# A change to a kernel

A Trainium2 kernel in raw Bass for eight cores. Each change is traced through the code before it is run; then its result is given, and at the end why.

## The inputs

From the reference program:

~~~python
kernel_name = 'mk_prb_d1_jaxref_r8_a3f553'
~~~

The reference program's inputs, by name, type and shape, before any split over the cores:

~~~text
L0_attn_hidden_states: float32 [2, 2048, 128]
L0_attn_Wqkv: float32 [128, 384]
L0_attn_bqkv: float32 [384]
L0_attn_Wout: float32 [128, 128]
L0_attn_bout: float32 [128]
L0_ffn_Wqkv: float32 [6, 128, 3072]
L0_ffn_q_scale: float32 [6, 64]
L0_ffn_k_scale: float32 [6, 64]
L0_ffn_Wo: float32 [6, 1024, 128]
L0_ffn_ln_g: float32 [6, 128]
L0_ffn_ln_b: float32 [6, 128]
L0_ffn_W1: float32 [6, 128, 682]
L0_ffn_b1: float32 [6, 682]
L0_ffn_W2: float32 [6, 341, 128]
L0_ffn_b2: float32 [6, 128]
~~~

## The kernel

This version passes the check below. Parts that the changes do not touch are left out, as marked.

~~~python
import math
from collections import namedtuple
from contextlib import ExitStack
import numpy as np
import concourse.bass as bass
from concourse import mybir
P = 128
BATCH, SEQ, D = 2, 2048, 128
DEPTH, HEADS, DH = 6, 16, 64
INNER = HEADS * DH
WIN = 32
WINS = P // WIN
# ... lines 13 to 16 left out
FROWS = [P, P, FF - 2 * P]
NH, NDH, NM = 16, 8, 64
NL = SEQ // NM
PINV_ITERS = 6
PAIRS = NH // 2
# ... lines 22 to 32 left out
BT = SEQ // P
LN_TILES = BT + LOCAL
CHUNK = 4 * P
CHUNKS = SEQ // CHUNK
# ... lines 37 to 44 left out
C_IDENT = C_ROT + 4 * LOCAL * DH
C_DECAY = C_IDENT + P
C_EARLIER = C_DECAY + 1
C_HEAD = C_EARLIER + 1
C_PAIR = C_HEAD + NH
C_MASK = C_PAIR + 2 * NDH
# ... lines 51 to 65 left out
    half = np.arange(0, DH, 2, dtype=np.float32)
# ... lines 67 to 92 left out
def after(eng, sem, n):
    if n >= 0:
        eng.wait_ge(sem, n + 1)
def run_steps(step, n_units, lag, unit, lead=0):
    for s in range(-lead, n_units + lag):
        step(lambda k: unit(s - k) if 0 <= s - k < n_units else None)
# ... lines 99 to 101 left out
def plain_unit(g):
# ... lines 103 to 105 left out
def program(nc, hid, slab, a_wqkv, a_bqkv, a_wout, a_bout, wqkv, q_scale, k_scale, wo, ln_g, ln_b, w1, b1, w2, b2,
# ... lines 107 to 109 left out
    ALU, ACT, AX = mybir.AluOpType, mybir.ActivationFunctionType, mybir.AxisListType
    ctx = ExitStack()
    with ctx:
        def sb(name, shape, dt=fp32, scope=ctx):
            return scope.enter_context(nc.sbuf_tensor(name, shape, dt))
        def sem(name):
            return ctx.enter_context(nc.semaphore(name))
        psum = ctx.enter_context(nc.psum_tensor("psum", [P, 8 * 512], fp32))
        bank = [psum[:, i * 512:(i + 1) * 512] for i in range(8)]
        xa = sb("xa", [P, LOCAL * P + 1])
        att = sb("att", [P, SLAB_TILES, D])
        consts = sb("consts", [P, C_MASK])
        rot = consts[:, C_ROT:C_IDENT].rearrange("p (k t d) -> p k t d", k=4, t=LOCAL)
        ident = consts[:, C_IDENT:C_IDENT + P]
        decay = consts[:, C_DECAY:C_DECAY + 1]
        earlier = consts[:, C_EARLIER:C_EARLIER + 1]
        identb = sb("identb", [P, P], bf16)
# ... lines 127 to 162 left out
        klb = sb("klb", [P, NH, NM])
        yb, yT = sb("yb", [P, P]), sb("yT", [P, P])
        yw = sb("yw", [P, PAIRS, D])
        parity = sb("parity", [P, 2])
        wout2 = sb("wout2", [P, 2, D])
        awout = sb("awout", [P, D])
        with ExitStack() as ny:
            xb = sb("xb", [P, SEQ], scope=ny)
            xq = sb("xq", [P, SLAB], scope=ny)
            xl = sb("xl", [P, NM], scope=ny)
            a_land, a_in = sem("a_land"), sem("a_in")
            aw = sb("aw", [P, 3 * D], scope=ny)
            ab = sb("ab", [P, 3], scope=ny)
# ... lines 176 to 182 stand in the diff
            qlb_hi, qlb_lo = sb("qlb_hi", [P, NH, NM], part, scope=ny), sb("qlb_lo", [P, NH, NM], part, scope=ny)
            zb = sb("zb", [P, PAIRS, 2 * NDH], scope=ny)
            qscale = 1.0 / math.sqrt(NDH)
            a_bias, a_lp, a_ql, a_klo = (sem(n) for n in ("a_bias", "a_lp", "a_ql", "a_klo"))
            a_k_mm, a_kT, a_v_mm, a_vT, a_vtr, a_v = (sem(n) for n in ("a_k_mm", "a_kT", "a_v_mm", "a_vT", "a_vtr", "a_v"))
            a_q, a_qT = sem("a_q"), sem("a_qT")
            Q_PARTS = [slice(i, min(i + CHUNK, SLAB)) for i in range(0, SLAB, CHUNK)]
            with ExitStack() as scope:
                xtok = sb("xtok", [P, LN_TILES, D], scope=scope)
                stats = sb("stats0", [P, LN_TILES, 6], scope=scope)
# ... lines 193 to 198 left out
                x_first, x_zero, s_newton = sem("x_first"), sem("x_zero"), sem("s_newton")
                with nc.Block() as block:
                    @block.sync
                    def _(sp):
                        src = hid.rearrange("(n p) d -> p n d", p=P)
                        sp.dma_start(xtok[:, 0:8, :], src[:, 0:8, :]).then_inc(x_first, 16)
                        sp.dma_start(xtok[:, 8:BT, :], src[:, 8:BT, :]).then_inc(x_in, 16)
                        sp.dma_start(xtok[:, BT:, :], slab.rearrange("(n p) d -> p n d", p=P)).then_inc(x_in, 16)
                        sp.dma_start(consts[:, :], const[:, 0:C_MASK]).then_inc(c_in, 16)
                        sp.dma_start(mask32[:, :], const[:, C_MASK:]).then_inc(m_in, 16)
# ... lines 209 to 230 left out
                        load_w1(sp, 0)
                        load_wo(sp, 0)
                        load_w2(sp, 0)
                        sp.wait_ge(a_in, 64)
                    @block.gpsimd
                    def _(pool):
# ... lines 237 to 242 stand in the diff
                            nc.gpsimd.tensor_tensor(kT_lo[:, c], kT[:, n % 2, :], kT_hi[:, c], ALU.subtract).then_inc(a_klo, 1)
                        pool.wait_ge(a_in, 64)
                        pool.wait_ge(s_init, 3)
                        nc.gpsimd.tensor_tensor(att[:, :, :], att[:, :, :], about[:, :].unsqueeze(1).broadcast_to([P, SLAB_TILES, D]),
                                                ALU.add).then_inc(a_bias, 1)
                    @block.vector
                    def _(dve):
                        mean, var, diff, r, sq = (small[:, k, :] for k in (0, 1, 2, 4, 5))
                        def moments(n):
# ... lines 252 to 256 left out
                            nc.vector.tensor_tensor(mean[:, b], stats[:, b, 1], stats[:, b, 4], ALU.add).then_inc(s_stat, 1)
                            nc.vector.tensor_tensor(diff[:, b], stats[:, b, 1], stats[:, b, 4], ALU.subtract).then_inc(s_stat, 1)
                            nc.vector.tensor_tensor(var[:, b], stats[:, b, 2], stats[:, b, 5], ALU.add).then_inc(s_stat, 1)
                            dve.wait_ge(s_stat, done + 3)
                            nc.vector.tensor_scalar(mean[:, b], mean[:, b], 0.5, None, ALU.mult).then_inc(s_stat, 1)
                            nc.vector.tensor_tensor(diff[:, b], diff[:, b], diff[:, b], ALU.mult).then_inc(s_stat, 1)
                            nc.vector.tensor_scalar(var[:, b], var[:, b], 1.0 / D, EPS, ALU.mult, ALU.add).then_inc(s_stat, 1)
                            dve.wait_ge(s_stat, done + 6)
                            nc.vector.scalar_tensor_tensor(out=var[:, b], in0=diff[:, b], scalar=0.25, in1=var[:, b], op0=ALU.mult,
                                                           op1=ALU.add).then_inc(s_stat, 1)
                        def normalise(n):
# ... lines 268 to 270 left out
                            nc.vector.tensor_tensor(sq[:, b], r[:, b], r[:, b], ALU.mult).then_inc(s_newton, 1)
                            dve.wait_ge(s_newton, 3 * n + 1)
                            nc.vector.scalar_tensor_tensor(out=sq[:, b], in0=sq[:, b], scalar=-0.5, in1=var[:, b], op0=ALU.mult,
                                                           op1=ALU.mult).then_inc(s_newton, 1)
# ... lines 275 to 315 left out
                    def _(act):
                        nc.scalar.preload_act_table_set("natural_log_exp_and_others")
                        for n, (first, end) in enumerate(BATCHES):
# ... lines 319 to 322 left out
                            nc.scalar.activation(small[:, 4, b], small[:, 3, b], ACT.Exp, scale=-0.5).then_inc(s_ln, 1)
                        def put(n):
# ... lines 325 to 327 left out
                            if first < BT:
                                nc.scalar.copy(xb[:, first * P:(first + count) * P], src).then_inc(s_put, 1)
# ... lines 330 to 335 left out
                            nc.scalar.copy(xq[:, q_at:q_at + count * P - skip], src[:, skip:]).then_inc(s_put, 1)
                        act.wait_ge(a_in, 64)
                        def step(at):
                            u = at(0)
                            if u:
                                after(act, a_k_mm, u.g)
                                after(act, a_klo, u.g - 2)
                                nc.scalar.activation(kT[:, u.slot, :], bank[2 + u.slot][:, :], ACT.Identity, bias=ab[:, 1:2])
                                nc.scalar.activation(kT_hi[:, u.n * CHUNK:(u.n + 1) * CHUNK], bank[2 + u.slot][:, :], ACT.Identity,
                                                     bias=ab[:, 1:2]).then_inc(a_kT, 1)
                                after(act, a_v_mm, u.g)
                                after(act, a_vtr, u.g - 2)
                                nc.scalar.activation(vTc[:, u.slot, :], bank[4 + u.slot][:, :], ACT.Identity,
                                                     bias=ab[:, 2:3]).then_inc(a_vT, 1)
# ... lines 350 to 356 stand in the diff
                            step(lambda k: plain_unit(n - 1 - k) if 0 <= n - 1 - k < CHUNKS else None)
                        act.wait_ge(a_land, 2)
                        for k, c in enumerate(Q_PARTS):
                            after(act, a_q, k)
                            nc.scalar.activation(qTa[:, c], bank[k][:, 0:c.stop - c.start], ACT.Identity, scale=qscale, bias=ab[:, 0:1])\
                                .then_inc(a_qT, 1)
                    @block.tensor
                    def _(pe):
                        pe.wait_ge(c_in, 16)
                        def step(at):
                            u = at(0)
                            if u:
                                x = xb[:, u.n * CHUNK:(u.n + 1) * CHUNK]
                                after(pe, s_put, u.n)
                                after(pe, a_kT, u.g - 2)
                                nc.tensor.matmul(bank[2 + u.slot][:, :], aw[:, D:2 * D], x, start=True, stop=True).then_inc(a_k_mm, 1)
                                after(pe, a_vT, u.g - 2)
                                nc.tensor.matmul(bank[4 + u.slot][:, :], aw[:, 2 * D:3 * D], x, start=True, stop=True).then_inc(a_v_mm, 1)
                            u = at(1)
                            if u:
                                after(pe, a_vT, u.g)
                                after(pe, a_v, u.g - 2)
                                for j in range(4):
                                    last = nc.tensor.transpose(bank[6 + u.slot][:, j * P:(j + 1) * P], vTc[:, u.slot, j * P:(j + 1) * P], ident)
                                last.then_inc(a_vtr, 1)
                        for n, (first, count) in enumerate(GROUPS):
# ... lines 383 to 389 left out
                            if n == len(GROUPS) - 1:
# ... lines 391 to 393 left out
                                for k in range(2):
                                    nc.tensor.matmul(bank[2 + 2 * k][:, 0:NM], aw[:, k * D:(k + 1) * D], xl[:, :], start=True, stop=True)\
                                        .then_inc(a_lp, 1)
                            step(lambda k: plain_unit(n - 1 - k) if 0 <= n - 1 - k < CHUNKS else None)
                        pe.wait_ge(s_put, len(GROUPS))
                        for k, c in enumerate(Q_PARTS):
                            nc.tensor.matmul(bank[k][:, 0:c.stop - c.start], aw[:, 0:D], xq[:, c], start=True, stop=True).then_inc(a_q, 1)
            GR, PER = 4, PAIRS // 4
            x2 = sb("x2", [P, GR, PER, NM], scope=ny)
            e2 = sb("e2", [P, PAIRS, NM], scope=ny)
# ... lines 404 to 437 stand in the diff
                            nc.vector.tensor_reduce(m2[:, :], s2, AX.X, ALU.max).then_inc(c_x, 1)
                            dve.wait_ge(c_x, 2)
                            nc.vector.tensor_tensor(e2[:, :, :], s2, m2[:, :].unsqueeze(2).broadcast_to([P, PAIRS, NM]),
                                                    ALU.subtract).then_inc(c_x, 1)
                        def landmarks_norm():
                            dve.wait_ge(c_x, 4)
                            nc.vector.tensor_reduce(d2[:, :], e2[:, :, :], AX.X, ALU.add).then_inc(c_x, 1)
                            dve.wait_ge(c_x, 5)
                            nc.vector.reciprocal(m2[:, :], d2[:, :]).then_inc(c_x, 1)
# ... lines 447 to 583 stand in the diff
                i_v, i_kv, i_kvt, i_kvT, i_t1, i_a, i_t2, i_b, i_t3, i_vn = (
                    sem(n) for n in ("i_v", "i_kv", "i_kvt", "i_kvT", "i_t1", "i_a", "i_t2", "i_b", "i_t3", "i_vn"))
                y_mm_a = sem("y_mm_a")
                with nc.Block() as block:
                    def lane(b):
                        return bank[b][:, 0:PER * NM].rearrange("p (j c) -> p j c", j=PER)
                    def product(out_bank, left_T, right, g):
                        for j in range(PER):
                            for h in range(2):
                                last = nc.tensor.matmul(out_bank[rows(h), j * NM:(j + 1) * NM], left_T[rows(h), g, j, :],
# ... lines 594 to 596 left out
                    def _(pe):
# ... lines 598 to 603 left out
                        for it in range(PINV_ITERS):
                            n = GR * it
                            v = viT if it else x2T
                            for g in range(GR):
                                after(pe, i_v, n + g)
                                product(bank[2 * g], v, x2, g).then_inc(i_kv, 1)
                                product(bank[2 * g + 1], x2, v, g).then_inc(i_kvt, 1)
                            for g in range(GR):
                                after(pe, i_kvT, n + g)
                                after(pe, i_t1, n + g)
                                product(bank[2 * g], kvT, ti, g).then_inc(i_a, 1)
                            for g in range(GR):
                                after(pe, i_t2, n + g)
                                product(bank[2 * g], kvT, ti, g).then_inc(i_b, 1)
                            for g in range(GR):
# ... lines 619 to 624 stand in the diff
                                                        viT[rows(h), m // PER, m % PER, :], zb[rows(h), m, :], start=True, stop=True)
                        last.then_inc(y_mm_a, 1)
                    @block.sync
                    def _(sp):
                        for i in range(STAGES, PIECES):
                            load_wqkv(sp, 0, i)
                    @block.gpsimd
                    def _(pool):
                        for i in range(PIECES):
                            c = slice(i * PIECE, (i + 1) * PIECE)
# ... lines 635 to 637 left out
                            nc.gpsimd.tensor_tensor(wqkv_lo[:, 0, c], stage[:, i % STAGES, :], wqkv_hi[:, 0, c], ALU.subtract).then_inc(w_low, 1)
                        pool.wait_ge(p_in, 16 * N_LOADS)
                        for k in range(4):
                            make_table(0, k)
                        for a in range(2):
# ... lines 643 to 648 stand in the diff
                                for g in range(GR):
                                    after(dve, ready, n + g)
                                    if k == 0:
# ... lines 652 to 657 stand in the diff
                    def _(act):
                        for g in range(GR):
                            after(act, c_xT, g)
                            nc.scalar.copy(x2T[:, g, :, :], lane(2 * g)).then_inc(i_v, 1)
                        for it in range(PINV_ITERS):
                            n = GR * it
# ... lines 664 to 669 stand in the diff
        with ExitStack() as scope:
            def buf(name, shape, dt=fp32):
                return sb(name, shape, dt, scope)
            xs_hi, xs_lo = buf("xs_hi", [P, 2, P], part), buf("xs_lo", [P, 2, P], part)
            sq = buf("sq", [P, 2 * UW])
# ... lines 675 to 698 left out
            d_s, d_max, d_sub, d_e, d_sum, d_rd, d_n, d_tr, d_pT, d_o, d_add = (sem(n) for n in (
# ... lines 700 to 739 left out
            with nc.Block() as block:
                @block.sync
                def _(sp):
                    def step(at):
# ... lines 744 to 777 left out
                def _(pool):
# ... lines 779 to 829 left out
                    def step(at):
                        run(q_normal, at(1))
                        run(k_sine, at(1))
                        run(k_normal, at(1))
                        run(low_and_tables, at(0))
                        run(q_sine, at(0))
                        run(x_low, first_half(at(-1)))
                        run(p_normal, at(2))
# ... lines 838 to 841 left out
                def _(act):
                    def gelu(u):
                        after(act, f2_gate, u.n)
                        after(act, f2_h, u.n - 1)
                        for k in range(FK):
                            last = nc.scalar.activation(ge[0:FROWS[k], k, :], bX[0:FROWS[k], k * P:(k + 1) * P], ACT.Gelu,
                                                        bias=par[0:FROWS[k], u.layer, B_GATE + k:B_GATE + k + 1])
# ... lines 849 to 870 left out
                    def exponent(u):
                        after(act, sub_done, u.g)
                        nc.scalar.activation(e[:, u.half, :, :], e[:, u.half, :, :], ACT.Exp).then_inc(e_ready, 1)
# ... lines 874 to 943 left out
                    def step(at):
                        run(gelu, tile(at(8)))
                        run(w_high_part, at(0))
                        run(k_halo, at(1))
                        run(q_square, at(0))
                        run(exponent, at(2))
                        run(k_square, at(0))
                        run(x_high, first_half(at(-1)))
                        run(q_copy, at(1))
                        run(xn_copy, tile(at(7)))
                        run(p_copy, at(3))
                        run(k_copy, at(1))
                        run(ffn_root, tile(at(6)))
                        run(o_copy, at(4))
                        run(qk_root, at(0))
                        run(v_copy, at(0))
# ... lines 960 to 970 left out
                def _(dve):
# ... lines 972 to 990 left out
                    def maximum(u):
                        after(dve, s_mm, u.g)
                        after(dve, sub_done, u.g - 2)
                        nc.vector.tensor_reduce(sm[:, u.half, :], s_view, AX.X, ALU.max).then_inc(max_done, 1)
# ... lines 995 to 1012 left out
                    def subtract(u):
# ... lines 1014 to 1125 left out
                    def step(at):
                        run(maximum, at(2))
                        run(hidden, tile(at(8)))
                        run(ffn_moments, tile(at(6)))
                        run(ffn_aggregate, tile(at(6)))
                        run(subtract, at(2))
                        run(ffn_normal, tile(at(7)))
                        run(ffn_variance, tile(at(6)))
                        run(ffn_add, tile(at(8)))
                        run(q_rotate, at(0))
                        run(squares, at(0))
                        run(denominators, at(2))
                        run(attention_add, tile(at(5)))
                        run(reciprocals, at(2))
                        run(guard, at(0))
                        run(k_rotate, at(0))
                        newton(at(0), tile(at(6)))
# ... lines 1143 to 1159 left out
                def _(pe):
# ... lines 1161 to 1186 left out
                    def scores(u):
                        after(pe, qb_ready, u.g)
                        after(pe, kb_ready, u.g)
                        after(pe, sub_done, u.g - 1)
                        nc.tensor.matmul(bS[:, :], identb[:, :], mask[:, 0 if u.t == HALO_TILES else 1, :], start=True, stop=True)
                        for c in range(UP):
                            for w in range(WINS):
                                i = ((c // 2 * 2 + w // 2) * 2 + c % 2) * 2 * WIN
                                for a in range(2):
                                    at_row = (w % 2 * 2 + a) * WIN
                                    last = nc.tensor.matmul(
                                        bS[at_row:at_row + WIN, i:i + 2 * WIN], qb[rows(a), c, w * WIN:(w + 1) * WIN],
                                        kb[rows(a), u.half, c, w * WIN:w * WIN + 2 * WIN], start=False, stop=True, skip_group_check=True)
                        last.then_inc(s_mm, 1)
# ... lines 1201 to 1248 left out
                    def weighted(u):
# ... lines 1250 to 1257 left out
                        by_pair = bO[:, :].rearrange("p (a x w q) -> p a x w q", a=2, x=2, w=WINS)
# ... lines 1259 to 1316 left out
                    def step(at):
                        run(k_turn, at(2))
                        run(v_project, at(1))
                        run(gate, tile(at(8)))
                        run(scores, at(2))
                        run(value, tile(at(8)))
                        run(x_turn, tile(at(6)))
                        run(k_project, at(0))
                        run(q_project, at(0))
                        run(ffn_out, tile(at(8)))
                        run(p_turn, at(3))
                        run(xn_turn, tile(at(7)))
                        run(q_turn, at(1))
                        run(weighted, at(4))
                        run(project_out, at(5))
# ... lines 1332 to 1358 left out
    for core in range(CORES):
        batch, end = x[core // PER_BATCH], ENDS[core % PER_BATCH]
        start = end - SLAB - HALO_TILES * P
        before = np.zeros((max(-start, 0), D), x.dtype)
# ... lines 1363 to 1371 left out
    for core in range(CORES):
# ... lines 1373 to 1376 left out
~~~

## The check

Each version is built for the chip and then run in the instruction-level simulator with its race detector on. The run must end, and the outputs must be finite and agree with the reference within bounds. A version can fail by a data race, a semaphore race, a deadlock, NaN or inf, wrong values, a read of memory that it has not written, or a refusal by the build. The simulator fills memory that was never written with NaN and refuses most reads of bytes that still belong to an earlier tile.

## Change 1, to the kernel above

~~~diff
--- before.py
+++ after.py
@@ -176,7 +176,7 @@
             about = sb("about", [P, D], scope=ny)
             kT = sb("kT_a", [P, 2, CHUNK], scope=ny)
             kT_hi, kT_lo = sb("kT_hi", [P, SEQ], part, scope=ny), sb("kT_lo", [P, SEQ], part, scope=ny)
-            vt = sb("vt_a", [P, BT, D], scope=ny)
+            vt = sb("vt_a", [P, BT, PAIRS, 32], scope=ny)
             vTc = sb("vTc", [P, 2, CHUNK], scope=ny)
             ql, kl = sb("ql", [P, NM], scope=ny), sb("kl", [P, NM], scope=ny)
             qlb = sb("qlb", [P, NH, NM], scope=ny)
@@ -237,6 +237,7 @@
                         nc.gpsimd.memset(xa[64:P, 0:1], 0.0).then_inc(x_zero, 1)
                         pool.wait_ge(x_zero, 1)
                         nc.gpsimd.memset(par[:, :, :], 0.0).then_inc(f_par, 1)
+                        nc.gpsimd.memset(vt[:, :, :, 2 * NDH:], 1.0)
                         for n in range(CHUNKS):
                             after(pool, a_kT, n)
                             c = slice(n * CHUNK, (n + 1) * CHUNK)
@@ -350,7 +351,8 @@
                             u = at(1)
                             if u:
                                 after(act, a_vtr, u.g)
-                                nc.scalar.copy(vt[:, u.n * 4:u.n * 4 + 4, :], bank[6 + u.slot][:, :].rearrange("p (a c) -> p a c", a=4))\
+                                nc.scalar.copy(vt[:, u.n * 4:u.n * 4 + 4, :, 0:2 * NDH],
+                                               bank[6 + u.slot][:, :].rearrange("p (a n d) -> p a n d", a=4, n=PAIRS))\
                                     .then_inc(a_v, 1)
                         for n in range(len(GROUPS)):
                             put(n)
@@ -404,34 +406,58 @@
             m2, d2 = sb("m2", [P, PAIRS], scope=ny), sb("d2", [P, PAIRS], scope=ny)
             idc = sb("idc", [P, 3, NM], scope=ny)
             c_s, c_x = sem("c_s"), sem("c_x")
+            nmz = sb("nmz", [P, CHUNKS, 2, P], bf16, scope=ny)
+            negative = nmz[:, :, :, :].rearrange("p c s (g z) -> p g s c z", z=32)[:, :, :, :, 0]
+            zall = sb("zall", [P, CHUNKS, PAIRS, 32], scope=ny)
+            zm, rz, fz = sb("zm", [P, PAIRS], scope=ny), sb("rz", [P, PAIRS], scope=ny), sb("fz", [P, CHUNKS, PAIRS], scope=ny)
+            zsum = sb("zsum", [P, PAIRS, 2 * NDH + 1], scope=ny)
+            z_w, z_f, z_done = sem("z_w"), sem("z_f"), sem("z_done")
             with ExitStack() as inner:
-                p3 = sb("p3", [P, 2, SEQ], scope=inner)
-                p3T = sb("p3T", [P, 2, CHUNK], scope=inner)
-                nmx, nm2 = sb("nmx", [P, 2], scope=inner), sb("nm2", [P, 2, 2], scope=inner)
-                sum3, sum1, rsum3 = (sb("sum3", [P, 2, 2], scope=inner), sb("sum1", [P, 2], scope=inner),
-                                     sb("rsum3", [P, 2], scope=inner))
-                s3 = [psum[:, 0:SEQ // 2], psum[:, SEQ // 2:SEQ]]
-                zT = sb("zT", [P, 2, P], scope=inner)
+                ones, zero = sb("ones", [P, P], bf16, scope=inner), sb("zero", [P, P], bf16, scope=inner)
+                nT = sb("nT", [P, 2, 2 * P], bf16, scope=inner)
+                eT = sb("eT", [P, 2, 2, CHUNK], scope=inner)
+                zs = sb("zs", [P, 2 * P], scope=inner)
                 pick = sb("pick", [P, 2, 2 * NDH], scope=inner)
-                b_s, b_half, b_max, b_e, b_sum, b_rs, b_z, b_tr, b_u, b_zT, b_ztr, b_pick = (
-                    sem(n) for n in ("b_s", "b_half", "b_max", "b_e", "b_sum", "b_rs", "b_z", "b_tr", "b_u", "b_zT", "b_ztr", "b_pick"))
-                b_pT_act, b_pT_dve = sem("b_pT_act"), sem("b_pT_dve")
+                b_pick, b_parity = sem("b_pick"), sem("b_parity")
+                r_s, r_max, n_zero, n_tr, n_row = (sem(n) for n in ("r_s", "r_max", "n_zero", "n_tr", "n_row"))
+                t_s, t_e, t_z, z_c, z_tr, z_s = (sem(n) for n in ("t_s", "t_e", "t_z", "z_c", "z_tr", "z_s"))
+                ROUNDS = 4 * CHUNKS
+                def unit_of(k):
+                    n = k // 2
+                    return n // 4, n % 4 // 2, 2 * (n % 2) + k % 2
+                def row_bank(k):
+                    return bank[(0, 1, 3, 4, 5, 6)[k]] if k < 6 else bank[k % 2]
+                def z_bank(c):
+                    return bank[2 if c % 2 else 7]
                 with nc.Block() as block:
                     @block.gpsimd
                     def _(pool):
+                        nc.gpsimd.memset(nmz[:, :, :, :], 0.0)
+                        nc.gpsimd.memset(zero[:, :], 0.0)
+                        nc.gpsimd.memset(ones[:, :], 1.0).then_inc(n_zero, 1)
+                        pool.wait_ge(n_zero, 1)
                         for k, v in enumerate((7.0, 15.0, 13.0)):
                             for h in range(2):
                                 last = nc.gpsimd.tensor_scalar(idc[rows(h), k, :], ident[rows(h), rows(h)], v, None, ALU.mult)
                         last.then_inc(c_x, 1)
+                        pool.wait_ge(c_x, 1)
+                        nc.gpsimd.tensor_tensor(klb[:, :, :], kl[:, :].unsqueeze(1).broadcast_to([P, NH, NM]),
+                                                consts[:, C_HEAD:C_HEAD + NH].unsqueeze(2).broadcast_to([P, NH, NM]), ALU.mult)
                     @block.vector
                     def _(dve):
-                        s2 = bank[7][:, 0:PAIRS * NM].rearrange("p (n m) -> p n m", m=NM)
-                        nc.vector.tensor_reduce(pick[:, :, :], ident.rearrange("p (g a c) -> p a c g", g=4, a=2), AX.X, ALU.add)\
-                            .then_inc(b_pick, 1)
-                        dve.wait_ge(b_pick, 1)
-                        nc.vector.tensor_reduce(parity[:, :], pick[:, :, :], AX.X, ALU.add)
-                        nc.vector.tensor_tensor(klb[:, :, :], kl[:, :].unsqueeze(1).broadcast_to([P, NH, NM]),
-                                                consts[:, C_HEAD:C_HEAD + NH].unsqueeze(2).broadcast_to([P, NH, NM]), ALU.mult)
+                        s2 = bank[2][:, 0:PAIRS * NM].rearrange("p (n m) -> p n m", m=NM)
+                        def maximum(k):
+                            c, s, g = unit_of(k)
+                            after(dve, r_s, k)
+                            nc.vector.tensor_reduce(nmz[:, c, s, 32 * g:32 * g + 1], row_bank(k)[:, :], AX.X, ALU.max, negate=True)\
+                                .then_inc(r_max, 1)
+                        def row_copy(c):
+                            after(dve, n_tr, c)
+                            nc.vector.tensor_copy(nT[:, c % 2, :], z_bank(c)[:, 2 * P:4 * P]).then_inc(n_row, 1)
+                        def z_copy(c):
+                            after(dve, t_z, 4 * c + 3)
+                            after(dve, z_tr, c - 1)
+                            nc.vector.tensor_copy(zs[:, :], z_bank(c)[:, 0:2 * P]).then_inc(z_c, 1)
                         def landmarks_max():
                             dve.wait_ge(c_x, 1)
                             dve.wait_ge(c_s, 1)
@@ -447,137 +473,132 @@
                             dve.wait_ge(c_x, 6)
                             nc.vector.tensor_tensor(x2[:, :, :, :].rearrange("p g j c -> p (g j) c"), e2[:, :, :],
                                                     m2[:, :].unsqueeze(2).broadcast_to([P, PAIRS, NM]), ALU.mult).then_inc(c_x, 1)
-                        def step(at):
-                            u = at(0)
-                            if u:
-                                after(dve, b_max, u.g - 2)
-                                for h in range(2):
-                                    after(dve, b_s, 2 * u.g + h)
-                                    nc.vector.tensor_reduce(nm2[:, u.slot, h:h + 1], s3[h], AX.X, ALU.max, negate=True).then_inc(b_half, 1)
-                                after(dve, b_half, 2 * u.g + 1)
-                                after(dve, b_e, 2 * (u.g - 2) + 1)
-                                nc.vector.tensor_tensor(nmx[:, u.slot:u.slot + 1], nm2[:, u.slot, 0:1], nm2[:, u.slot, 1:2],
-                                                        ALU.min).then_inc(b_max, 1)
-                                if u.g == 0:
-                                    landmarks_max()
-                                if u.g == 1:
-                                    landmarks_norm()
-                            u = at(1)
-                            if u:
-                                after(dve, b_tr, 4 * u.g + 3)
-                                after(dve, b_u, 4 * u.g + 1)
-                                nc.vector.tensor_copy(p3T[:, 1, :], bank[5][:, :]).then_inc(b_pT_dve, 1)
-                                after(dve, b_u, 4 * u.g + 3)
-                                after(dve, b_ztr, u.g - 2)
-                                nc.vector.tensor_copy(zT[:, u.slot, :], bank[6][:, 0:P]).then_inc(b_zT, 1)
-                            u = at(2)
-                            if u:
-                                after(dve, b_rs, u.g)
-                                after(dve, b_ztr, u.g)
-                                nc.vector.scalar_tensor_tensor(
-                                    out=zb[:, u.n, :], in0=bank[7][:, 0:2 * NDH],
-                                    scalar=rsum3[:, u.slot:u.slot + 1], in1=consts[:, C_PAIR:C_MASK], op0=ALU.mult,
-                                    op1=ALU.mult).then_inc(b_z, 1)
-                            u = at(0)
-                            if u:
-                                after(dve, b_e, 2 * u.g + 1)
-                                after(dve, b_rs, u.g - 2)
-                                nc.vector.tensor_tensor(sum1[:, u.slot:u.slot + 1], sum3[:, u.slot, 0:1], sum3[:, u.slot, 1:2], ALU.add)\
-                                    .then_inc(b_sum, 1)
-                                after(dve, b_sum, u.g)
-                                after(dve, b_z, u.g - 2)
-                                nc.vector.reciprocal(rsum3[:, u.slot:u.slot + 1], sum1[:, u.slot:u.slot + 1]).then_inc(b_rs, 1)
-                        run_steps(step, PAIRS, 2, plain_unit)
+                        dve.wait_ge(n_zero, 1)
+                        for k in range(8):
+                            maximum(k)
+                        row_copy(0)
+                        maximum(8)
+                        maximum(9)
+                        landmarks_max()
+                        for h in range(ROUNDS):
+                            if h % 4 == 3 and h // 4 + 1 < CHUNKS:
+                                row_copy(h // 4 + 1)
+                            for k in (2 * h + 10, 2 * h + 11):
+                                if k < 2 * ROUNDS:
+                                    maximum(k)
+                            if h % 4 == 0 and h >= 4:
+                                z_copy(h // 4 - 1)
+                            if h == 1:
+                                landmarks_norm()
+                            if h == 2:
+                                nc.vector.tensor_reduce(pick[:, :, :], ident.rearrange("p (g a c) -> p a c g", g=4, a=2), AX.X, ALU.add)\
+                                    .then_inc(b_pick, 1)
+                                dve.wait_ge(b_pick, 1)
+                                nc.vector.tensor_reduce(parity[:, :], pick[:, :, :], AX.X, ALU.add)
+                        z_copy(CHUNKS - 1)
                     @block.scalar
                     def _(act):
-                        def step(at):
-                            u = at(1)
-                            if u:
-                                for j in range(3):
-                                    after(act, b_tr, 4 * u.g + j)
-                                    after(act, b_u, 4 * u.g + j - 2)
-                                    nc.scalar.copy(p3T[:, j % 2, :], bank[4 + j % 2][:, :]).then_inc(b_pT_act, 1)
-                            u = at(0)
-                            if u:
-                                after(act, b_max, u.g)
-                                after(act, b_tr, 4 * (u.g - 2) + 3)
-                                after(act, b_sum, u.g - 2)
-                                for h in range(2):
-                                    nc.scalar.activation(p3[:, u.slot, h * SEQ // 2:(h + 1) * SEQ // 2], s3[h], ACT.Exp,
-                                                         bias=nmx[:, u.slot:u.slot + 1],
-                                                         accum_out=sum3[:, u.slot, h:h + 1]).then_inc(b_e, 1)
-                                if u.g == 0:
-                                    act.wait_ge(c_x, 3)
-                                    nc.scalar.activation(e2[:, :, :], e2[:, :, :], ACT.Exp).then_inc(c_x, 1)
-                        run_steps(step, PAIRS, 2, plain_unit)
+                        def exponent(h):
+                            after(act, t_s, h)
+                            after(act, t_z, h - 2)
+                            b = 3 + 2 * (h % 2)
+                            nc.scalar.activation(eT[:, h % 2, :, :], psum[:, b * 512:(b + 2) * 512].rearrange("p (i k) -> p i k", i=2), ACT.Exp)\
+                                .then_inc(t_e, 1)
+                        def z_store(c):
+                            after(act, z_tr, c)
+                            nc.scalar.copy(zall[:, c, :, :], z_bank(c)[:, 2 * P:4 * P].rearrange("p (n d) -> p n d", d=32)).then_inc(z_s, 1)
+                        for h in range(ROUNDS):
+                            exponent(h)
+                            if h == 0:
+                                act.wait_ge(c_x, 3)
+                                nc.scalar.activation(e2[:, :, :], e2[:, :, :], ACT.Exp).then_inc(c_x, 1)
+                            if h % 4 == 2 and h >= 6:
+                                z_store((h - 6) // 4)
+                        z_store(CHUNKS - 1)
                     @block.tensor
                     def _(pe):
-                        def scores(u, half):
-                            after(pe, b_e, 2 * (u.g - 1) + half)
-                            q_hi, q_lo = (q[:, 2 * u.n:2 * u.n + 2, :].rearrange("p h m -> p (h m)") for q in (qlb_hi, qlb_lo))
-                            for c in (2 * half, 2 * half + 1):
-                                k = slice(c * CHUNK, (c + 1) * CHUNK)
-                                nc.tensor.matmul(bank[c][:, :], q_hi, kT_hi[:, k], start=True, stop=False)
-                                nc.tensor.matmul(bank[c][:, :], q_hi, kT_lo[:, k], start=False, stop=False)
-                                last = nc.tensor.matmul(bank[c][:, :], q_lo, kT_hi[:, k], start=False, stop=True)
-                            last.then_inc(b_s, 1)
-                        def transposes(u, j):
-                            after(pe, b_e, 2 * u.g + j // 2)
-                            if j == 0:
-                                after(pe, b_pT_act, 3 * (u.g - 1) + 2)
-                            elif j == 1:
-                                after(pe, b_pT_dve, u.g - 1)
-                            else:
-                                after(pe, b_pT_act, 3 * u.g + j - 2)
-                            for i in range(4):
-                                last = nc.tensor.transpose(bank[4 + j % 2][:, i * P:(i + 1) * P],
-                                                           p3[:, u.slot, (4 * j + i) * P:(4 * j + i + 1) * P], ident)
-                            last.then_inc(b_tr, 1)
-                        def products(u, j):
-                            if j < 3:
-                                after(pe, b_pT_act, 3 * u.g + j)
-                            else:
-                                after(pe, b_pT_dve, u.g)
-                            for i in range(4):
-                                last = nc.tensor.matmul(
-                                    bank[6][32 * i:32 * i + 32, 0:P], vt[:, 4 * j + i, u.n // 2 * 32:u.n // 2 * 32 + 32],
-                                    p3T[:, j % 2, i * P:(i + 1) * P], start=(j == 0), stop=(j == 3))
-                            last.then_inc(b_u, 1)
-                        def step(at):
-                            u = at(0)
-                            if u:
-                                scores(u, 0)
-                            u = at(1)
-                            if u:
-                                transposes(u, 0)
-                                transposes(u, 1)
-                            u = at(0)
-                            if u:
-                                scores(u, 1)
-                                if u.g == 0:
-                                    for c in range(PAIRS):
-                                        last = nc.tensor.matmul(bank[7][:, c * NM:(c + 1) * NM],
-                                                                qlb[:, 2 * c:2 * c + 2, :].rearrange("p h m -> p (h m)"),
-                                                                kl[:, :], start=True, stop=True)
-                                    last.then_inc(c_s, 1)
-                            u = at(2)
-                            if u:
-                                after(pe, b_zT, u.g)
-                                after(pe, b_z, u.g - 1)
+                        def by_rows(k, n):
+                            c, s, g = unit_of(k)
+                            r, p = slice(32 * g, 32 * g + 32), 2 * g + s
+                            if n == 0:
+                                after(pe, r_max, k - 2 if k >= 8 else k - 6)
+                            q, kk = (qlb_hi, kT_hi) if n == 0 else (qlb_hi, kT_lo) if n == 1 else (qlb_lo, kT_hi)
+                            return nc.tensor.matmul(row_bank(k)[:, :], q[r, 2 * p:2 * p + 2, :].rearrange("p h m -> p (h m)"),
+                                                    kk[r, c * CHUNK:(c + 1) * CHUNK], start=(n == 0), stop=(n == 2))
+                        def by_keys(h, i, n):
+                            c, g = h // 4, 2 * (h % 2) + i
+                            r, out = slice(32 * g, 32 * g + 32), bank[3 + g]
+                            if n == 0:
+                                after(pe, n_row, c)
+                                after(pe, t_e, h - 2)
+                                return nc.tensor.matmul(out[:, :].rearrange("p (a m) -> p a m", a=2), ones[r, :],
+                                                        nT[r, c % 2, :].unsqueeze(1).broadcast_to([32, 2, 2 * P]), start=True, stop=True)
+                            a, n = (n - 1) // 3, (n - 1) % 3
+                            t = 4 * c + 2 * (h % 4 // 2) + a
+                            q, kk = (qlb_hi, kT_hi) if n == 0 else (qlb_lo, kT_hi) if n == 1 else (qlb_hi, kT_lo)
+                            return nc.tensor.matmul(out[:, a * 2 * P:(a + 1) * 2 * P], kk[r, t * P:(t + 1) * P],
+                                                    q[r, 4 * g:4 * g + 4, :].rearrange("p h m -> p (h m)"), start=False, stop=(n == 2), skip_group_check=True)
+                        def products(h):
+                            c, half = h // 4, h % 2
+                            after(pe, t_e, h)
+                            for a in range(2):
+                                t = 4 * c + 2 * (h % 4 // 2) + a
+                                for i in range(2):
+                                    for s in range(2):
+                                        n = 2 * i + s
+                                        last = nc.tensor.matmul(
+                                            z_bank(c)[32 * n:32 * n + 32, half * P:(half + 1) * P], vt[:, t, 4 * half + n, :],
+                                            eT[:, h % 2, i, a * 2 * P + s * P:a * 2 * P + (s + 1) * P],
+                                            start=False, stop=True, skip_group_check=True)
+                            last.then_inc(t_z, 1)
+                        def rows_turn(c):
+                            after(pe, r_max, 8 * c + 7)
+                            after(pe, z_s, c - 2)
+                            if c == 1:
                                 pe.wait_ge(c_x, 3)
-                                pe.wait_ge(b_pick, 1)
-                                nc.tensor.matmul(bank[7][:, 0:2 * NDH], zT[:, u.slot, :], pick[:, u.n % 2, :], start=True, stop=True)\
-                                    .then_inc(b_ztr, 1)
-                            u = at(1)
-                            if u:
-                                after(pe, b_zT, u.g - 1)
-                                products(u, 0)
-                                transposes(u, 2)
-                                products(u, 1)
-                                transposes(u, 3)
-                                products(u, 2)
-                                products(u, 3)
-                        run_steps(step, PAIRS, 2, plain_unit)
+                            for s in range(2):
+                                nc.tensor.matmul(z_bank(c)[:, (2 + s) * P:(3 + s) * P], nmz[:, c, s, :], identb[:, :], start=True, stop=True)
+                            nc.tensor.matmul(z_bank(c)[:, 0:2 * P], zero[:, :], nmz[:, c, :, :].rearrange("p s c -> p (s c)"),
+                                             start=True, stop=True).then_inc(n_tr, 1)
+                        def z_turn(c):
+                            after(pe, z_c, c)
+                            for half in range(2):
+                                last = nc.tensor.transpose(z_bank(c)[:, (2 + half) * P:(3 + half) * P], zs[:, half * P:(half + 1) * P], ident)
+                            last.then_inc(z_tr, 1)
+                        def landmark_scores():
+                            for n in range(PAIRS):
+                                last = nc.tensor.matmul(bank[2][:, n * NM:(n + 1) * NM],
+                                                        qlb[:, 2 * n:2 * n + 2, :].rearrange("p h m -> p (h m)"), kl[:, :], start=True, stop=True)
+                            last.then_inc(c_s, 1)
+                        pe.wait_ge(n_zero, 1)
+                        for q in range(5):
+                            for n in range(3):
+                                for i in range(2):
+                                    last = by_rows(2 * q + i, n)
+                                    if n == 2:
+                                        last.then_inc(r_s, 1)
+                            if q == 2:
+                                landmark_scores()
+                        rows_turn(0)
+                        for h in range(ROUNDS):
+                            for n in range(7):
+                                for i in range(2):
+                                    last = by_keys(h, i, n)
+                                if n == 6:
+                                    last.then_inc(t_s, 1)
+                                if n in (0, 1, 3) and h + 5 < ROUNDS:
+                                    for i in range(2):
+                                        last = by_rows(2 * h + 10 + i, (0, 1, 3).index(n))
+                                        if n == 3:
+                                            last.then_inc(r_s, 1)
+                            if h % 4 == 3 and h // 4 + 1 < CHUNKS:
+                                rows_turn(h // 4 + 1)
+                            if h:
+                                products(h - 1)
+                            if h % 4 == 1 and h >= 5:
+                                z_turn((h - 5) // 4)
+                        products(ROUNDS - 1)
+                        z_turn(CHUNKS - 1)
             with ExitStack() as inner:
                 x2T, viT, kvT, ti = (sb(n, [P, GR, PER, NM], scope=inner) for n in ("x2T", "viT", "kvT", "ti"))
                 c_xT = sem("c_xT")
@@ -619,6 +640,7 @@
                                 after(pe, i_t3, n + g)
                                 product(bank[2 * g + 1], ti, v, g).then_inc(i_vn, 1)
                         after(pe, i_v, GR * PINV_ITERS + GR - 1)
+                        pe.wait_ge(z_done, 1)
                         for m in range(PAIRS):
                             for h in range(2):
                                 last = nc.tensor.matmul(bank[0][rows(h), m * 2 * NDH:(m + 1) * 2 * NDH],
@@ -643,6 +665,33 @@
                             nc.gpsimd.tensor_scalar(wout2[:, a, :], awout[:, :], parity[:, a:a + 1], None, ALU.mult)
                     @block.vector
                     def _(dve):
+                        def combine(n):
+                            by_pair = zall[:, :, :, :].rearrange("p c n d -> p (c n) d")[:, :, 0:2 * NDH + 1]
+                            if n == 0:
+                                nc.vector.tensor_reduce(zm[:, :], negative[:, :, :, :], AX.X, ALU.min).then_inc(z_w, 1)
+                                dve.wait_ge(z_w, 1)
+                                nc.vector.tensor_tensor(fz[:, :, :].rearrange("p c (g s) -> p g s c", s=2),
+                                                        zm[:, :].rearrange("p (g s) -> p g s", s=2).unsqueeze(3).broadcast_to([P, 4, 2, CHUNKS]),
+                                                        negative[:, :, :, :], ALU.subtract).then_inc(z_w, 1)
+                            elif n == 1:
+                                dve.wait_ge(z_f, 1)
+                                nc.vector.tensor_tensor(by_pair, by_pair, fz[:, :, :].rearrange("p c n -> p (c n)").unsqueeze(2)
+                                                        .broadcast_to([P, CHUNKS * PAIRS, 2 * NDH + 1]), ALU.mult).then_inc(z_w, 1)
+                            elif n == 2:
+                                dve.wait_ge(z_w, 3)
+                                nc.vector.tensor_reduce(zsum[:, :, :], zall[:, :, :, :].rearrange("p c n d -> p n d c")[:, :, 0:2 * NDH + 1, :],
+                                                        AX.X, ALU.add).then_inc(z_w, 1)
+                            elif n == 3:
+                                dve.wait_ge(z_w, 4)
+                                nc.vector.reciprocal(rz[:, :], zsum[:, :, 2 * NDH]).then_inc(z_w, 1)
+                                dve.wait_ge(z_w, 5)
+                                nc.vector.tensor_tensor(zsum[:, :, 0:2 * NDH], zsum[:, :, 0:2 * NDH],
+                                                        rz[:, :].unsqueeze(2).broadcast_to([P, PAIRS, 2 * NDH]), ALU.mult).then_inc(z_w, 1)
+                            elif n == 4:
+                                dve.wait_ge(z_w, 6)
+                                nc.vector.tensor_tensor(zb[:, :, :], zsum[:, :, 0:2 * NDH],
+                                                        consts[:, C_PAIR:C_MASK].unsqueeze(1).broadcast_to([P, PAIRS, 2 * NDH]),
+                                                        ALU.mult).then_inc(z_done, 1)
                         for it in range(PINV_ITERS):
                             n = GR * it
                             for k, (ready, done) in enumerate(((i_kv, i_t1), (i_a, i_t2), (i_b, i_t3))):
@@ -652,6 +701,7 @@
                                         after(dve, i_vn, n + g - GR)
                                     nc.vector.tensor_tensor(ti[:, g, :, :], idc[:, k, :].unsqueeze(1).broadcast_to([P, PER, NM]),
                                                             lane(2 * g), ALU.subtract).then_inc(done, 1)
+                                combine(3 * it + k)
                         dve.wait_ge(y_mm_a, 1)
                         nc.vector.tensor_copy(yb[:, :], bank[0][:, 0:PAIRS * 2 * NDH])
                     @block.scalar
@@ -664,6 +714,9 @@
                             for g in range(GR):
                                 after(act, i_kvt, n + g)
                                 nc.scalar.copy(kvT[:, g, :, :], lane(2 * g + 1)).then_inc(i_kvT, 1)
+                            if it == 0:
+                                act.wait_ge(z_w, 2)
+                                nc.scalar.activation(fz[:, :, :], fz[:, :, :], ACT.Exp).then_inc(z_f, 1)
                             for g in range(GR):
                                 after(act, i_vn, n + g)
                                 nc.scalar.mul(viT[:, g, :, :], lane(2 * g + 1), 0.25).then_inc(i_v, 1)
~~~

### Trace

1. Hunks, in order.
 - `vt` grows from [P, BT, D] to [P, BT, PAIRS, 32].
 - Pool sets `vt[:, :, :, 2 * NDH:]` to 1.0.
 - ScalarE's `a_v` copy now writes `vt[..., 0:2 * NDH]`.
 - New `nmz`, `zall`, `zm`, `rz`, `fz`, `zsum` and semaphores `z_w`, `z_f`, `z_done`. Block 2 gets new buffers, semaphores, `row_bank`, `z_bank`; Pool gains memsets and `klb`, DVE gains `maximum`, `row_copy`, `z_copy`.
 - The pair pipeline on DVE, ACT and PE becomes 16 rounds over banks 0-7.
 - Block 3: PE waits `z_done`, DVE calls `combine`, ACT takes an Exp of `fz`.

2. `vt`. Pool writes columns 16..31 of each 32; ScalarE writes 0..15 from a bank viewed as [P,4,8,16]. The bytes are disjoint. The memset carries no increment, but its readers, `products`, are in the next Block, as are the readers of ScalarE's `vt` copies. Each element has a writer.

3. Space. `vt` gains 8192 bytes per partition, `zall` 4096, `nmz` 2048, the rest about 740. Block 2 gives back `p3` 16384 and `p3T` 4096 and takes `eT` 8192, `zs` 1024, `nT` 1024, `ones` and `zero` 512. Block 1 gains 8 KiB beside `xtok`; its total depends on left-out lines and cannot be formed.

4. Row scores. `unit_of(k)`: k=0 is (c0,s0,g0), k=9 is (c1,s0,g1), k=31 is (c3,s1,g3). Banks: k=0..5 use 0,1,3,4,5,6; k=6,7 use 0,1; then k%2. Is a bank overwritten before its maximum is read? k=6 waits `r_max` for k=0, k=7 for k=1, k=8 for k=6, k=31 for k=29. These are exactly the previous users. The wait also separates different row tiles of one bank, which the Trainium skill's PSUM page requires. The operands start at partitions 0/32/64/96, tile positions that the TensorE page of the Trainium skill allows.

5. Negated maxima. Pool clears `nmz` and `zero`, then sets `ones` to 1.0 with `n_zero`; the Pool queue is strict FIFO per core, and DVE and PE wait `n_zero`. DVE then writes column 32g of `nmz[:, c, s]`. `rows_turn(c)` waits `r_max` 8c+7, all eight units of chunk c. Its identity products give row 32g of columns 256..511 the value -max of query q, other rows 0. The zero matmul clears the bank's bits but not its data and writes zeros with bits set in columns 0..255. Later `start=False` products therefore add onto zero. bf16 rounding of the maximum is harmless, as `combine` uses the same stored value. Maximum is a selection, not an accumulation.

6. `identb` is read earlier than in the old block 2. Its writer is in left-out lines; the main block's `scores` reads it with no wait of its own in sight, which suggests a writer in an earlier Block, though not which one. This remains a small uncertainty.

7. Key scores. Round h uses banks 3,4 (even) or 5,6 (odd), g=2(h%2)+i. Banks 3-6 held k=2..5; `n_row` 0 follows `maximum(7)` on DVE, so they are drained. Later reuse waits `t_e` h-2. `ones[r,:]` times `nT[r]` sums 32 rows, only one non-zero, giving -max; the three products add hi/lo terms of heads 4g..4g+3, whose 32 partitions are exactly 32g..32g+31. Each bank has one row tile in this phase.

8. Exponent and products. `exponent(h)` waits `t_s` h and `t_z` h-2, covering the two-slot `eT`. `products` uses n=2i+s and `vt` pair 4*half+n = 2g+s, matching `eT` columns s*P. Output partitions 32n are distinct column tiles, columns are by half. `z_turn` moves queries to partitions, so `zall[:, c, pair, d]` has values in d 0..15 and the denominator in d 16.

9. Bank 2/7 sharing: can DVE or ACT read while PE writes? At h=3 `rows_turn(1)` writes bank 2 (after `c_x` 3, when the landmark read is done), then `products(2)` goes to bank 7, then round 4 waits `n_row` 1 before any product reaches bank 2. `z_copy(0)` waits `t_z` 3; PE's next write to bank 7 is `z_turn(0)` at h=5, which waits `z_c` 0. `z_store(0)` waits `z_tr` 0; `rows_turn(2)` at h=7 waits `z_s` 0. The last ones, `z_copy(3)`, `z_turn(3)`, `z_store(3)`, chain alike. `zs` is guarded by `z_tr` c-1. `nT` slot c%2 is rewritten after `n_tr` c, which PE completes, in order, after its readers of c-2.

10. Deadlock, tried by hand.
 - Start: PE issues k=0..9; k=9 needs `r_max` 7, from DVE's first eight maxima. `rows_turn(0)` follows, then `row_copy(0)`; no PE wait at that point needs `maximum(8)`.
 - h=3: by_rows 16,17 need maxima 14,15, made in DVE's trip h=2. `rows_turn(1)` needs `r_max` 15, the same. DVE's trip 3 waits `n_tr` 1, then takes 16,17.
 - h=7: `rows_turn(2)` needs `z_s` 0, after `exponent(6)`, which needs `t_z` 4 from PE's h=5 and `t_s` 6. `z_copy(0)` in DVE's trip 4 needs `products(3)` from PE's h=4, issued after by_rows 18,19 that DVE wants first. It closes.
 - h=15: no by_rows and no `rows_turn`; the tails run singly.

11. `c_x`: Pool 1, DVE max 2, subtract 3, ACT Exp 4, DVE 5, 6, 7. Each increment awaits the previous one, so no wait is met by a stranger. Pool's `klb` now runs after `c_x` 1 and ends with the Block.

12. `combine` runs at n=0..4 of 18. n=0: `zm` = min over chunks, `z_w` 1; `fz` = zm - negative = max_c - max, at most 0, `z_w` 2. ACT waits 2 after its four `kvT` copies, so `i_a` does not hang on it; `z_f` 1. n=1 scales `zall`, 3; n=2 sums over c, 4; n=3 reciprocal 5, multiply 6; n=4 writes `zb`, `z_done`. The denominator is at least about 1 and finite. PE's `z_done` wait stands after the inverse, long after n=4, and covers the moved `zb` write.

13. Operand shapes. `negative` is [P,4,2,4] reduced into `zm` [P,8]: counts agree, and the order g*2+s is the pair. The printed [P,1] outputs of 2-D reductions show that ranks need not match. Patterns have at most three free dims; each DVE reduction or copy takes one PSUM input.

14. The forecast is a pass. The riskiest access is PE reusing banks 2 and 7 for turned maxima, sums and turned sums; `after(pe, z_s, c - 2)` with `z_c` closes it. What remains is a refusal over unseen space or a builder check on the bf16 reduction, and the unseen `identb` writer.

Verdict before the run: it passes the check (chance of passing: 76 in 100).

### Result

The version passed the check. It also gave the right result on a Trainium2 chip.

## Why change 1 passed

A near version failed with a data race:

~~~text
PsumBankConflict: PSUM bank conflict (core 0): DVE READ(psum) and the earlier PE WRITE(psum) both use PSUM bank 7, partitions 0-31, and nothing orders them: the earlier instruction is PE instruction #91 and engine DVE is only synchronized with PE instructions through #90.
Prior Instruction I-589 :  PE Matmult out=[dt.float32@psum_set+3584:[[4096, 128], [1, 256]]] in=[dt.bfloat16@nmz_set:[[1024, 128], [1, 256]], dt.bfloat16@zero_set:[[128, 128], [1, 128]]] start_tensor_calc=True stop_tensor_calc=True tile_size=(128, 128) tile_position=(0, 0) 
[cut]
~~~

From that version to this one:

~~~diff
--- before.py
+++ after.py
@@ -558,7 +558,7 @@
                                 pe.wait_ge(c_x, 3)
                             for s in range(2):
-                                last = nc.tensor.matmul(z_bank(c)[:, (2 + s) * P:(3 + s) * P], nmz[:, c, s, :], identb[:, :], start=True, stop=True)
-                            last.then_inc(n_tr, 1)
-                            nc.tensor.matmul(z_bank(c)[:, 0:2 * P], zero[:, :], nmz[:, c, :, :].rearrange("p s c -> p (s c)"), start=True, stop=True)
+                                nc.tensor.matmul(z_bank(c)[:, (2 + s) * P:(3 + s) * P], nmz[:, c, s, :], identb[:, :], start=True, stop=True)
+                            nc.tensor.matmul(z_bank(c)[:, 0:2 * P], zero[:, :], nmz[:, c, :, :].rearrange("p s c -> p (s c)"),
+                                             start=True, stop=True).then_inc(n_tr, 1)
                         def z_turn(c):
                             after(pe, z_c, c)
~~~

The change could most easily have broken in `rows_turn(c)`, which prepares one bank for two consumers. PE writes the turned maxima to columns 256..511 of `z_bank(c)`, then zeros to columns 0..255 of the same bank. DVE's `row_copy(c)` waits `after(dve, n_tr, c)` and reads columns 256..511. The columns differ but the bank does not, and the Trainium skill's PSUM page says that a different address in the same bank and quadrant still collides, so PSUM must be guarded by bank and quadrant.

Here `.then_inc(n_tr, 1)` sits on the zero matmul, the last of the three. MATMULs complete in program order, so the wait covers all three.

In the near version the increment sat on the second identity matmul, through `last.then_inc(n_tr, 1)`, and the zero matmul came after it. The message shows that pair: the matmul reading `zero_set` and writing 256 columns of bank 7 is PE instruction #91, and DVE was synchronised only through #90. Moving the increment by one matmul closes it. The two versions differ in nothing else that is printed.

The next PE writes to that bank, in `products`, come after `by_keys` has waited `after(pe, n_row, c)`, so `row_copy` has finished by then.

The trace in hindsight. The forecast was right. Steps 5, 7 and 9 decide it, but step 5 describes the zero matmul only as clearing bits and writing zeros; no step says that `n_tr` rides on it, which is the line that the near run tests. Step 14 names `z_s` and `z_c` as the closing line; they guard later reuse of banks 2 and 7, not this pair.

No step that the verdict rests on is false; step 2 holds, since `products` in the next Block is the only printed reader of `vt`. Two phrases are inexact: step 6 speaks as if the old block 2 read `identb`, but its printed lines read only `ident`, and step 13's "each DVE reduction or copy takes one PSUM input" should say at most one, since the reductions into `pick`, `zm` and `zsum` read SBUF alone.

Steps 3 and 6 rested on left-out lines; the result settles space, the builder's acceptance and `identb`.

To carry over. When a PSUM bank gets several matmuls before another engine reads any part of it, check that the semaphore increment is on the last matmul into that bank or on a later one, not on the last one into the columns read.
